# A change to a kernel

A Trainium2 kernel in raw Bass. Each change is traced through the code before it is run; then its result is given, and at the end why.

## The inputs

From the reference program:

~~~python
kernel_name = 'mk_gnn_resnorm_d4_gnn_r32_69cb88'
~~~

The reference program's inputs, by name, type and shape:

~~~text
x: float32 [3125, 128]
src: int32 [103125]
dst: int32 [103125]
edge_weight: float32 [103125]
L0_gnn_weight: float32 [128, 128]
L0_gnn_b: float32 [128]
L1_gnn_W: float32 [128, 128]
L1_gnn_att_src: float32 [4, 32]
L1_gnn_att_dst: float32 [4, 32]
L1_gnn_gat_bias: float32 [128]
L1_gnn_skip_W: float32 [128, 128]
L1_gnn_skip_b: float32 [128]
L1_gnn_ln_g: float32 [128]
L1_gnn_ln_b: float32 [128]
L2_gnn_Wq: float32 [128, 128]
L2_gnn_Wk: float32 [128, 128]
L2_gnn_Wv: float32 [128, 128]
L2_gnn_Wo: float32 [128, 128]
L3_gnn_w1_l: float32 [128, 256]
L3_gnn_w1_r: float32 [128, 256]
L3_gnn_b1: float32 [256]
L3_gnn_w2_l: float32 [256, 128]
L3_gnn_w2_r: float32 [256, 128]
L3_gnn_b2: float32 [128]
~~~

## The kernel

This version passes the check below. Parts that the changes do not touch are left out, as marked.

~~~python
from contextlib import ExitStack
import concourse.bass as bass
from concourse import mybir
F32 = mybir.dt.float32
BF16 = mybir.dt.bfloat16
I32 = mybir.dt.int32
I16 = mybir.dt.int16
ALU = mybir.AluOpType
ACT = mybir.ActivationFunctionType
AX_X = mybir.AxisListType.X
P = 128
N = 3125
D = 128
E = 103125
NT = -(-N // P)
NP = NT * P
REST = N - (NT - 1) * P
BANK = 512
CW = 400
NCW = NP // CW
HALF = NP // 2
HB = NCW // 2
UN = 5
HEADS = 4
PAIR = 64
C = D // HEADS
# ... lines 27 to 49 left out
EPS_LN = 1e-5
# ... lines 51 to 58 left out
        self.L0_gnn_weight = ins["L0_gnn_weight"]
        self.L0_gnn_b = ins["L0_gnn_b"]
        self.L1_gnn_W = ins["L1_gnn_W"]
        self.L1_gnn_att_src = ins["L1_gnn_att_src"]
        self.L1_gnn_att_dst = ins["L1_gnn_att_dst"]
# ... lines 64 to 78 left out
class NormBuffers:
    def __init__(self, sb, layer):
        self.s6 = sb(f"{layer}_ln_s6", [P, NT, 6])
        self.mean = sb(f"{layer}_ln_mean", [P, NT])
        self.dif = sb(f"{layer}_ln_dif", [P, NT])
        self.var = sb(f"{layer}_ln_var", [P, NT])
        self.root = sb(f"{layer}_ln_root", [P, NT])
def edge_tables(nc, k):
    with ExitStack() as ctx:
        def sb(name, shape, dt=F32):
            return ctx.enter_context(nc.sbuf_tensor(name, shape, dt))
        def sem(name):
            return ctx.enter_context(nc.semaphore(name))
# ... lines 92 to 95 left out
        pair = sb("pair", [P, ECT, P, 2])
# ... lines 97 to 104 left out
        ones = sb("ones", [P, P])
# ... lines 106 to 117 left out
        own = sb("own", [P, WT, 2 * P])
# ... lines 119 to 125 left out
        end = sb("end", [P, WT])
        crowd = sb("crowd", [P, WT])
        first = sb("first", [P, WT])
        more = sb("more", [P, WT])
        past = sb("past", [P, WT])
        before = sb("before", [P, WT])
        nought = sb("nought", [P, 2 * (NP - ROWS) * NP // P])
        ps = ctx.enter_context(nc.psum_tensor("ps_tab", [P, 8, BANK], F32))
# ... lines 134 to 141 left out
        block = ctx.enter_context(nc.Block())
# ... lines 143 to 147 left out
        BW = BT * P
# ... lines 149 to 219 left out
            def step(ins):
                count[0] += 1
                ins.then_inc(dve_done, 1)
                dve.wait_ge(dve_done, count[0])
# ... lines 224 to 365 left out
def build_matrices(nc, k):
    with ExitStack() as ctx:
        def sb(name, shape, dt=F32):
            return ctx.enter_context(nc.sbuf_tensor(name, shape, dt))
        def sem(name):
            return ctx.enter_context(nc.semaphore(name))
# ... lines 372 to 375 left out
        ps = ctx.enter_context(nc.psum_tensor("bm_ps", [P, 8, BANK], F32))
        used, lows, made, copied, redo_step, redo_made, redo_used, redo_copied, redo_stored = map(
            sem, ("bm_used", "bm_lows", "bm_made", "bm_copied", "bm_redo_step", "bm_redo_made", "bm_redo_used",
                  "bm_redo_copied", "bm_redo_stored"))
        stored = [[sem(f"bm_stored{s}{h}") for h in range(2)] for s in range(2)]
        block = ctx.enter_context(nc.Block())
        WHY = "the tables' ranges lie inside the columns"
        BANKS = 4
        PER_BANK = LW // BANKS
# ... lines 385 to 387 left out
        MOST = LAPS * LW * NCH
# ... lines 389 to 517 left out
def tile_columns(t, width=D, per_bank=4):
    return t // per_bank, (t % per_bank) * width
def flat(ps, columns=NP):
    return ps[:, :, :].rearrange("p b c -> p (b c)")[:, 0:columns]
def tiles_of(ps):
    return flat(ps).rearrange("p (t d) -> p t d", d=D)
def project(pe, ps, left, weights):
    for t in range(NT):
        b, c = tile_columns(t)
        for n, (lt, w) in enumerate(zip(left, weights)):
            last = pe.matmul(ps[:, b, c:c + D], lt[:, t * P:(t + 1) * P], w, start=n == 0, stop=True,
                             skip_group_check=n > 0)
    return last
def turn(pe, ps, nodes, ident):
    for t in range(NT):
        b, c = tile_columns(t)
        last = pe.transpose(ps[:, b, c:c + P], nodes[:, t, :], ident)
    return last
# ... lines 536 to 538 left out
        last = pe.transpose(ps[:, b, c:c + P], feats[:, t * P:(t + 1) * P], ident)
# ... lines 540 to 545 left out
        self.eng, self.sem, self.n = eng, sem, 0
    def step(self, ins):
        self.n += 1
        ins.then_inc(self.sem, 1)
        self.eng.wait_ge(self.sem, self.n)
def normalise(dve, ch, b, src, dst, var_ready, root_ready, n):
    for t in range(NT):
        last = dve.bn_stats(b.s6[:, t, :], src[:, t, :])
# ... lines 554 to 560 left out
    dve.tensor_scalar(b.var[:], b.var[:], 1.0 / D, EPS_LN, ALU.mult, ALU.add).then_inc(var_ready, 1)
    dve.wait_ge(root_ready, 2 * n - 1)
    ch.step(dve.reciprocal(b.root[:], b.root[:]))
    ch.step(dve.scalar_tensor_tensor(b.mean[:], b.mean[:], -1.0, b.root[:], ALU.mult, ALU.mult))
    dve.sem_inc(var_ready, 1)
    wide = [P, SPLIT, D]
    src, dst = src[:, 0:SPLIT], dst[:, 0:SPLIT]
    ch.step(dve.tensor_tensor(dst, src, b.root[:, 0:SPLIT].unsqueeze(2).to_broadcast(wide), ALU.mult))
    ch.step(dve.tensor_tensor(dst, dst, b.mean[:, 0:SPLIT].unsqueeze(2).to_broadcast(wide), ALU.add))
    dve.wait_ge(root_ready, 2 * n)
def normalise_rest(act, b, src, dst, var_ready, root_ready, n):
    act.wait_ge(var_ready, 2 * n - 1)
    act.activation(b.root[:], b.var[:], ACT.Sqrt).then_inc(root_ready, 1)
    act.wait_ge(var_ready, 2 * n)
# ... lines 575 to 619 stand in the diff
    rows = matrix.rearrange("(t p) c -> t p c", p=P)
    with sp.Fori(0, NT // UN) as lap:
        for u in range(UN):
            t = lap * UN + u
# ... lines 624 to 635 stand in the diff
def mean_over_edges(nc, k, name, nodes, out_t, inv_deg, load_inv):
    with ExitStack() as ctx:
        def sem(what):
            return ctx.enter_context(nc.semaphore(f"{name}_{what}"))
        ring = ctx.enter_context(nc.sbuf_tensor(f"{name}_ring", [P, UN, NP], F32))
        left = ctx.enter_context(nc.sbuf_tensor(f"{name}_left", [P, UN, D], F32))
        counts = ctx.enter_context(nc.sbuf_tensor(f"{name}_counts", [P, UN, NP], BF16))
        parts = ctx.enter_context(nc.sbuf_tensor(f"{name}_parts", [P, UN, PARTS, D], BF16))
        ps = ctx.enter_context(nc.psum_tensor(f"{name}_ps", [P, 8, BANK], F32))
        loaded = [sem(f"loaded{u}") for u in range(UN)]
        left_ready, used, inv_in = sem("left_ready"), sem("used"), sem("inv_in")
        opened = sem("opened")
        rounded = sem("rounded")
        split = sem("split")
        block = ctx.enter_context(nc.Block())
# ... lines 651 to 657 left out
        def _(sp):
            load_tiles(sp, k.count_sr, ring, used, loaded)
            if load_inv:
                sp.dma_start(inv_deg[:], k.inv_deg_d.partition_broadcast(P)).then_inc(inv_in, 16)
        @block.gpsimd
        def _(pool):
            with pool.Fori(0, NT // UN) as lap:
                for u in range(UN):
# ... lines 666 to 669 left out
                    own = ring[:, u, bass.ds(t * P, P)]
# ... lines 671 to 695 left out
        def _(dve):
            def few():
                with dve.Fori(0, NT // UN) as lap:
                    for u in range(UN):
                        t = lap * UN + u
                        dve.wait_ge(left_ready, t + 1)
                        for i in range(PARTS):
                            dve.tensor_copy(parts[:, u, i, :], left[:, u, :]).then_inc(split, 1)
# ... lines 704 to 709 left out
                        dve.tensor_copy(counts[:, u, :], ring[:, u, :]).then_inc(rounded, 1)
# ... lines 711 to 713 left out
            dve.wait_ge(used, UN + NT)
            if load_inv:
# ... lines 716 to 812 stand in the diff
        def sem(name):
            return ctx.enter_context(nc.semaphore(name))
        TWO = 2
        WIDE = TWO * P
        SUPERS = -(-NT // TWO)
        LAST = SUPERS - 1
        RINGS = 6
        BLOCKS = 2
        PIECES = -(-NT // BLOCKS)
# ... lines 822 to 827 stand in the diff
        src_rows = sb("gr_src_rows", [P, HEADS, NP])
# ... lines 829 to 835 stand in the diff
        floor_u = sb("gr_floor_u", [P, HEADS, TWO])
        lift_u = sb("gr_lift_u", [P, HEADS, TWO])
        out_t = sb("gr_out_t", [P, P])
# ... lines 839 to 844 stand in the diff
         held_sp) = map(
            sem, ("gr_set_up", "gr_looped", "gr_masked", "gr_bests", "gr_small", "gr_ranged", "gr_turned", "gr_raised",
                  "gr_weighed", "gr_summed", "gr_drained", "gr_joined", "gr_kept", "gr_turned_n", "gr_taken_n",
                  "gr_stored", "gr_held", "gr_opened", "gr_levelled", "gr_held_sp"))
        node_stored = [sem(f"gr_node_stored{i}") for i in range(TWO)]
        block = ctx.enter_context(nc.Block())
        counts_out = k.count_sr.rearrange("(b p) c -> p b c", p=P)
        both = k.ident[0:ROWS, :].rearrange("p (q c) -> p q c", c=PAIR)[:, :, 0:C + 1]
        def need(eng, what, value):
            if not isinstance(value, int) or value > 0:
                eng.wait_ge(what, value)
        def is_super(g, which):
            return isinstance(g, int) and g == which
# ... lines 858 to 861 left out
        def each_super(eng, work):
            work(0)
            with eng.Fori(1, LAST - 1) as g:
                work(g)
            work(LAST - 1)
            work(LAST)
# ... lines 868 to 874 left out
        def _(sp):
# ... lines 876 to 882 left out
            def super_tile(g):
# ... lines 884 to 887 left out
                if not is_super(g, LAST):
                    for j in range(width(g + 1)):
                        load(g + 1, j)
                hold(sp, taken_n, counts_done(g), held_sp)
                w = width(g) * P
# ... lines 893 to 898 stand in the diff
            store_node(LAST, HEADS - 1)
            sp.wait_ge(stored, SUPERS * 16)
            for i in range(TWO):
                sp.wait_ge(node_stored[i], SUPERS * TWO * 16)
# ... lines 903 to 917 stand in the diff
                    pe.wait_ge(ranged, u + 1)
                    need(pe, raised, u * PIECES)
# ... lines 920 to 930 left out
            def turn_counts(g, part):
                first, blocks = ((0, CUT), (CUT, CUT), (2 * CUT, 1))[part]
# ... lines 933 to 976 left out
            def super_tile(g):
                for h in range(HEADS):
# ... lines 979 to 986 left out
                    if h == HEADS - 1 and not is_super(g, LAST):
# ... lines 988 to 990 left out
                    if before:
                        join(g0, h0)
# ... lines 993 to 1012 stand in the diff
                gather_chunk(LAST, HEADS - 1, i)
            join(LAST, HEADS - 1)
        @block.scalar
        def _(act):
            def mask(g, j):
                act.wait_ge(looped, g * TWO + (j + 1))
                need(act, bests, g * (2 * HEADS) - (1 - j))
                act.activation(closed[:, j], count[:, j], ACT.Relu, scale=-BIG, bias=big[:]).then_inc(masked, 1)
# ... lines 1021 to 1050 left out
            def super_tile(g):
                for h in range(HEADS):
# ... lines 1053 to 1061 left out
                    if h == 1 and not is_super(g, LAST):
                        for j in range(width(g + 1)):
                            mask(g + 1, j)
                    if h == HEADS - 1 and not is_super(g, LAST):
# ... lines 1066 to 1092 stand in the diff
                hold(dve, masked, g * TWO + (j + 1), held)
                done = g * (2 * HEADS) + (width(g) * h + j)
                if not isinstance(done, int) or done:
                    hold(dve, bests, done, held)
                n = columns(g)
                dve.tensor_tensor_reduce(out=unread[:, 0:n], in0=src_rows[:, h, 0:n],
                                         in1=closed[:, j, 0:n], scale=1.0, scalar=FLOOR, op0=ALU.subtract, op1=ALU.max,
                                         accum_out=best_u[:, h % TWO, j:j + 1]).then_inc(bests, 1)
            def level(g, pair):
                w = width(g)
                hs = slice(TWO * pair, TWO * pair + TWO)
                at = bass.ds(g * TWO, w)
                a_d8 = cols[:, HEADS + TWO * pair:HEADS + TWO * pair + TWO, at]
# ... lines 1106 to 1111 stand in the diff
                dve.scalar_tensor_tensor(top, top, 0.2, top, ALU.mult, ALU.max).then_inc(small, 1)
                dve.wait_ge(small, done + 2)
                dve.scalar_tensor_tensor(floor_u[:, hs, 0:w], top, -1.25, a_d2, ALU.mult, ALU.add).then_inc(small, 1)
                dve.wait_ge(small, done + 3)
                dve.tensor_tensor(lift_u[:, hs, 0:w], floor_u[:, hs, 0:w], a_d8, ALU.add).then_inc(levelled, 1)
# ... lines 1117 to 1140 left out
            def super_tile(g):
                for h in range(HEADS):
# ... lines 1143 to 1148 left out
                    if g2 is not None:
                        best(g2, h2, 0)
                    weigh_first(g, h)
                    if g2 is not None:
                        if width(g2) > 1:
# ... lines 1154 to 1162 stand in the diff
def finish_gat(nc, k):
    with ExitStack() as ctx:
        def sb(name, shape, dt=F32):
            return ctx.enter_context(nc.sbuf_tensor(name, shape, dt))
        def sem(name):
            return ctx.enter_context(nc.semaphore(name))
        XT = sb("fg_xt", [P, NP])
        node = sb("fg_node", [P, HEADS, NT, C + 1])
        inv = sb("fg_inv", [P, HEADS * NT])
        T = sb("fg_t", [P, NT, D])
# ... lines 1173 to 1176 left out
        ps = ctx.enter_context(nc.psum_tensor("fg_ps", [P, 8, BANK], F32))
        loaded, turned, copied, projected, chain, var_ready, root_ready = map(
            sem, ("fg_loaded", "fg_turned", "fg_copied", "fg_projected", "fg_chain", "fg_var", "fg_root"))
        block = ctx.enter_context(nc.Block())
        @block.sync
        def _(sp):
            sp.dma_start(node[:].rearrange("p h t c -> p h (t c)"), k.node_d).then_inc(loaded, 16)
            sp.dma_start(w[:], k.L1_gnn_skip_W).then_inc(loaded, 16)
            for n, v in enumerate((k.L1_gnn_gat_bias, k.L1_gnn_skip_b, k.L1_gnn_ln_g, k.L1_gnn_ln_b)):
                sp.dma_start(vecs[:, n], v.partition_broadcast(P)).then_inc(loaded, 16)
        @block.tensor
        def _(pe):
            turn(pe, ps, k.X, k.ident[:]).then_inc(turned, 1)
            pe.wait_ge(copied, 1)
            pe.wait_ge(loaded, 96)
            project(pe, ps, [XT], [w[:]]).then_inc(projected, 1)
        @block.scalar
        def _(act):
            act.wait_ge(turned, 1)
            act.activation(XT[:], flat(ps), ACT.Copy).then_inc(copied, 1)
            normalise_rest(act, b, T, T, var_ready, root_ready, 1)
            normalise_rest(act, b, T, k.X, var_ready, root_ready, 2)
# ... lines 1199 to 1218 left out
def attention_project(nc, k, QN, KT):
    with ExitStack() as ctx:
        wq = ctx.enter_context(nc.sbuf_tensor("ap_wq", [D, D], F32))
        wk = ctx.enter_context(nc.sbuf_tensor("ap_wk", [D, D], F32))
        ps = ctx.enter_context(nc.psum_tensor("ap_ps", [P, 8, BANK], F32))
        loaded = ctx.enter_context(nc.semaphore("ap_loaded"))
        turned = ctx.enter_context(nc.semaphore("ap_turned"))
        flipped = ctx.enter_context(nc.semaphore("ap_flipped"))
        made = ctx.enter_context(nc.semaphore("ap_made"))
        copied = ctx.enter_context(nc.semaphore("ap_copied"))
        block = ctx.enter_context(nc.Block())
        @block.sync
        def _(sp):
            sp.dma_start(wq[:], k.L2_gnn_Wq).then_inc(loaded, 16)
            sp.dma_start(wk[:], k.L2_gnn_Wk).then_inc(loaded, 16)
# ... lines 1234 to 1253 left out
        def _(dve):
            dve.wait_ge(turned, 1)
            dve.tensor_copy(k.XT[:, 4 * BANK:NP], flat(ps)[:, 4 * BANK:NP]).then_inc(flipped, 1)
            for b in range(NCW):
                dve.wait_ge(made, NCW + b + 1)
                dve.tensor_copy(KT[:, b * CW:(b + 1) * CW], ps[:, b, 0:CW])
def attend_rows(nc, k, QN, KT, acc_t, z, deg):
    with ExitStack() as ctx:
        def sb(name, shape, dt=F32):
            return ctx.enter_context(nc.sbuf_tensor(name, shape, dt))
        def sem(name):
            return ctx.enter_context(nc.semaphore(name))
        RING = 4
        PIECES = ((4, 0, 4), (5, 4, 4), (6, 8, 4), (4, 12, 4), (5, 16, 4), (6, 20, 4), (4, 24, 1))
# ... lines 1268 to 1271 left out
        left = sb("ar_left", [P, RING, P])
# ... lines 1273 to 1279 left out
        ps = ctx.enter_context(nc.psum_tensor("ar_ps", [P, 8, BANK], F32))
        loaded = [sem(f"ar_loaded{u}") for u in range(RING)]
# ... lines 1282 to 1284 left out
        block = ctx.enter_context(nc.Block())
# ... lines 1286 to 1294 left out
        def _(sp):
            def load(t, u, lap):
                sp.wait_ge(weighed, t * 2 + 2)
                load_rows(sp, counts[:, u, :], k.count_rs, t).then_inc(loaded[u], 16)
            each_tile_of(sp, load)
        @block.gpsimd
        def _(pool):
            pool.memset(big[:], BIG).then_inc(big_set, 1)
            def copy(t, u, lap):
                pool.wait_ge(scored, t * 2 + 2)
                pool.tensor_copy(left[:, u, :], QN[:, bass.ds(t * P, P)]).then_inc(left_ready, 1)
            each_tile_of(pool, copy)
# ... lines 1307 to 1358 left out
            def mask(t, u, lap):
                act.wait_ge(loaded[u], lap * 16 + 16)
                act.wait_ge(bounds, t * 2 + 1)
                act.activation(closed[:, u % 2], counts[:, u, :], ACT.Relu, scale=-BIG, bias=big[:]).then_inc(masked, 1)
# ... lines 1363 to 1414 left out
            def measure(t, u):
                dve.tensor_reduce(deg[:, bass.ds(t, 1)], counts[:, u % RING, :], AX_X, ALU.add)
# ... lines 1417 to 1439 left out
        def sb(name, shape, dt=F32):
            return ctx.enter_context(nc.sbuf_tensor(name, shape, dt))
        def sem(name):
            return ctx.enter_context(nc.semaphore(name))
# ... lines 1444 to 1451 left out
        T = sb("fa_t", [P, NT, D])
        b = NormBuffers(sb, "att")
        ps = ctx.enter_context(nc.psum_tensor("fa_ps", [P, 8, BANK], F32))
        loaded, joined, copied, projected, chain, var_ready, root_ready, x_ready, x_turned = map(
            sem, ("fa_loaded", "fa_joined", "fa_copied", "fa_projected", "fa_chain", "fa_var", "fa_root", "fa_x",
                  "fa_turned"))
        deg_ready, deg_turned, deg_copied, stored = map(sem, ("fa_deg_ready", "fa_deg_turned", "fa_deg_copied",
                                                               "fa_stored"))
        block = ctx.enter_context(nc.Block())
        @block.sync
        def _(sp):
            sp.dma_start(wv[:], k.L2_gnn_Wv).then_inc(loaded, 16)
            sp.dma_start(wo[:], k.L2_gnn_Wo).then_inc(loaded, 16)
            sp.wait_ge(deg_copied, 1)
            sp.dma_start(k.inv_deg_d.rearrange("(t p) -> t p", p=P), inv_t[:]).then_inc(stored, 16)
            sp.wait_ge(stored, 16)
# ... lines 1468 to 1510 left out
        def sb(name, shape, dt=F32):
            return ctx.enter_context(nc.sbuf_tensor(name, shape, dt))
        def sem(name):
            return ctx.enter_context(nc.semaphore(name))
# ... lines 1515 to 1521 left out
        ps = ctx.enter_context(nc.psum_tensor("sh_ps", [P, 8, BANK], F32))
        loaded, made, hid, y_made, y_out, own_made = map(
            sem, ("sh_loaded", "sh_made", "sh_hid", "sh_y_made", "sh_y_out", "sh_own_made"))
        block = ctx.enter_context(nc.Block())
# ... lines 1526 to 1555 left out
        def _(dve):
            dve.wait_ge(y_made, 1)
            dve.tensor_copy(Y[:], tiles_of(ps)).then_inc(y_out, 1)
# ... lines 1559 to 1569 left out
        def sb(name, shape, dt=F32):
            return ctx.enter_context(nc.sbuf_tensor(name, shape, dt))
        def sem(name):
            return ctx.enter_context(nc.semaphore(name))
        T = sb("fs_t", [P, NT, D])
        b = NormBuffers(sb, "sage")
        ps = ctx.enter_context(nc.psum_tensor("fs_ps", [P, 8, BANK], F32))
        chain, z_ready, gated, turned, var_ready, root_ready, x_ready, stored = map(
            sem, ("fs_chain", "fs_z", "fs_gated", "fs_turned", "fs_var", "fs_root", "fs_x", "fs_stored"))
        block = ctx.enter_context(nc.Block())
# ... lines 1580 to 1588 left out
        def _(act):
            act.wait_ge(z_ready, 1)
            act.activation(agg[:], agg[:], ACT.Sigmoid).then_inc(gated, 1)
            normalise_rest(act, b, T, T, var_ready, root_ready, 1)
        @block.tensor
        def _(pe):
            pe.wait_ge(gated, 1)
            turn_back(pe, ps, agg, k.ident[:]).then_inc(turned, 1)
        @block.sync
        def _(sp):
            sp.wait_ge(x_ready, 1)
            sp.dma_start(k.out[0:(NT - 1) * P, :].rearrange("(t p) d -> p t d", p=P), T[:, 0:NT - 1, :]
                         ).then_inc(stored, 16)
            sp.dma_start(k.out[(NT - 1) * P:N, :], T[0:REST, NT - 1, :]).then_inc(stored, 16)
            sp.wait_ge(stored, 32)
# ... lines 1604 to 1608 left out
        def _(pool):
            pool.sem_clear(range(min(free), max(free) + 1))
def program(nc, ins, out):
    k = Kernel(ins, out)
    def dram(name, shape, dt=F32):
        return nc.dram_tensor(name, shape, dt, kind="Internal").ap()
# ... lines 1615 to 1620 left out
    k.weight_rs = by_part[1]
# ... lines 1622 to 1624 left out
    with ExitStack() as ctx:
        def sb(name, shape, dt=F32):
            return ctx.enter_context(nc.sbuf_tensor(name, shape, dt))
        k.X = sb("X", [P, NT, D])
        k.ident = sb("ident", [P, P])
        k.zeros = sb("zeros", [P, CW], BF16)
        with ExitStack() as edges:
            def esb(name, shape, dt=F32):
                return edges.enter_context(nc.sbuf_tensor(name, shape, dt))
            k.chunk_in = [ctx.enter_context(nc.semaphore(f"chunk_in{b}")) for b in range(BATCHES)]
            k.own_in = [ctx.enter_context(nc.semaphore(f"own_in{b}")) for b in range(BATCHES)]
# ... lines 1636 to 1644 left out
            edge_tables(nc, k)
            build_matrices(nc, k)
        deg = sb("deg", [P, NT])
# ... lines 1648 to 1661 stand in the diff
        with (nc.sbuf_tensor("QN", [P, NP], F32) as QN, nc.sbuf_tensor("KT", [P, NP], F32) as KT,
              nc.sbuf_tensor("acc_t", [P, NP], F32) as acc_t, nc.sbuf_tensor("att_z", [P, NT, 2], F32) as z):
# ... lines 1664 to 1667 left out
        with (nc.sbuf_tensor("inv_deg", [P, NP], F32) as inv_deg, nc.sbuf_tensor("Y", [P, NT, D], F32) as Y,
              nc.sbuf_tensor("own_t", [P, NP], F32) as own_t, nc.sbuf_tensor("agg3", [P, NP], F32) as agg):
# ... lines 1670 to 1692 left out
~~~

## The check

Each version is built for the chip and then run in the instruction-level simulator with its race detector on. The run must end, and the outputs must be finite and agree with the reference within bounds. A version can fail by a data race, a semaphore race, a deadlock, NaN or inf, wrong values, a read of memory that it has not written, or a refusal by the build. The simulator fills memory that was never written with NaN and refuses most reads of bytes that still belong to an earlier tile.

## Change 1, to the kernel above

~~~diff
--- before.py
+++ after.py
@@ -575,45 +575,6 @@
     for t in range(SPLIT, NT):
         last = act.activation(dst[:, t], src[:, t], ACT.Identity, scale=b.root[:, t:t + 1], bias=b.mean[:, t:t + 1])
     last.then_inc(root_ready, 1)
-def aggregate(nc, k, name, matrix, nodes, out_t):
-    with ExitStack() as ctx:
-        ring = ctx.enter_context(nc.sbuf_tensor(f"{name}_ring", [P, UN, NP], F32))
-        left = ctx.enter_context(nc.sbuf_tensor(f"{name}_left", [P, UN, D], F32))
-        ps = ctx.enter_context(nc.psum_tensor(f"{name}_ps", [P, 8, BANK], F32))
-        loaded = [ctx.enter_context(nc.semaphore(f"{name}_loaded{u}")) for u in range(UN)]
-        left_ready = ctx.enter_context(nc.semaphore(f"{name}_left_ready"))
-        used = ctx.enter_context(nc.semaphore(f"{name}_used"))
-        block = ctx.enter_context(nc.Block())
-        @block.sync
-        def _(sp):
-            with sp.Fori(0, NT // UN) as lap:
-                for u in range(UN):
-                    t = lap * UN + u
-                    sp.wait_ge(used, t + 1)
-                    load_rows(sp, ring[:, u, :], matrix, t).then_inc(loaded[u], 16)
-        @block.gpsimd
-        def _(pool):
-            copy_left(pool, nodes, left, used, left_ready)
-        @block.tensor
-        def _(pe):
-            open_sums(pe, k, ps)
-            pe.sem_inc(used, UN)
-            with pe.Fori(0, NT // UN) as lap:
-                for u in range(UN):
-                    pe.wait_ge(loaded[u], lap * 16 + 16)
-                    pe.wait_ge(left_ready, lap * UN + (u + 1))
-                    for b in range(NCW):
-                        last = pe.matmul(ps[:, b, 0:CW], left[:, u, :], ring[:, u, b * CW:(b + 1) * CW],
-                                         start=False, stop=True, skip_group_check=True)
-                    last.then_inc(used, 1)
-        @block.scalar
-        def _(act):
-            act.wait_ge(used, UN + NT)
-            act.activation(out_t[:, 0:HALF].rearrange("p (b c) -> p b c", c=CW), ps[:, 0:HB, 0:CW], ACT.Copy)
-        @block.vector
-        def _(dve):
-            dve.wait_ge(used, UN + NT)
-            dve.tensor_copy(out_t[:, HALF:NP].rearrange("p (b c) -> p b c", c=CW), ps[:, HB:NCW, 0:CW])
 def load_rows(sp, tile, matrix, t):
     return sp.dma_start(tile.rearrange("p (t h l) -> p t h l", t=1, l=SL), matrix[:, bass.ds(t, 1)])
 def load_tiles(sp, matrix, ring, used, loaded):
@@ -624,12 +585,6 @@
             sp.wait_ge(used, t + 1)
             sp.dma_start(ring[:, u, :].unsqueeze(1), rows[bass.ds(t, 1)].rearrange("t p c -> p t c")
                          ).then_inc(loaded[u], 16)
-def copy_left(pool, nodes, left, used, left_ready):
-    with pool.Fori(0, NT // UN) as lap:
-        for u in range(UN):
-            t = lap * UN + u
-            pool.wait_ge(used, t + 1)
-            pool.tensor_copy(left[:, u, :].unsqueeze(1), nodes[:, bass.ds(t, 1), :]).then_inc(left_ready, 1)
 def open_sums(pe, k, ps):
     for b in range(NCW):
         pe.matmul(ps[:, b, 0:CW], k.zeros[:, 0:P], k.zeros[:, 0:CW], start=True, stop=True)
@@ -716,97 +671,7 @@
                 dve.wait_ge(inv_in, 16)
             dve.tensor_tensor(out_t[:].rearrange("p (b c) -> p b c", c=CW), ps[:, :, 0:CW],
                               inv_deg[:].rearrange("p (b c) -> p b c", c=CW), ALU.mult)
-def finish_gcn(nc, k, agg):
-    with ExitStack() as ctx:
-        def sb(name, shape, dt=F32):
-            return ctx.enter_context(nc.sbuf_tensor(name, shape, dt))
-        def sem(name):
-            return ctx.enter_context(nc.semaphore(name))
-        w = sb("gcn_w", [D, D])
-        bias = sb("gcn_bias", [P, D])
-        T = sb("gcn_t", [P, NT, D])
-        b = NormBuffers(sb, "gcn")
-        ps = ctx.enter_context(nc.psum_tensor("gcn_ps", [P, 8, BANK], F32))
-        loaded, projected, chain, var_ready, root_ready, x_ready, x_turned = map(
-            sem, ("gcn_loaded", "gcn_projected", "gcn_chain", "gcn_var", "gcn_root", "gcn_x", "gcn_turned"))
-        block = ctx.enter_context(nc.Block())
-        @block.sync
-        def _(sp):
-            sp.dma_start(w[:], k.L0_gnn_weight).then_inc(loaded, 16)
-            sp.dma_start(bias[:], k.L0_gnn_b.partition_broadcast(P)).then_inc(loaded, 16)
-        @block.tensor
-        def _(pe):
-            pe.wait_ge(loaded, 32)
-            project(pe, ps, [agg], [w[:]]).then_inc(projected, 1)
-            pe.wait_ge(x_ready, 1)
-            turn(pe, ps, k.X, k.ident[:]).then_inc(x_turned, 1)
-        @block.vector
-        def _(dve):
-            ch = Chain(dve, chain)
-            dve.wait_ge(projected, 1)
-            ch.step(dve.tensor_tensor(T[:], tiles_of(ps), bias[:].unsqueeze(1).to_broadcast([P, NT, D]), ALU.add))
-            ch.step(dve.scalar_tensor_tensor(T[:], T[:], 0.0, k.X[:], ALU.max, ALU.add))
-            normalise(dve, ch, b, T[:], k.X[:], var_ready, root_ready, 1)
-            dve.sem_inc(x_ready, 1)
-        @block.scalar
-        def _(act):
-            normalise_rest(act, b, T, k.X, var_ready, root_ready, 1)
-            act.wait_ge(x_turned, 1)
-            act.activation(k.XT[:, 0:NP], flat(ps), ACT.Copy)
-def gat_project(nc, k, heads, cols, watt):
-    with ExitStack() as ctx:
-        def sb(name, shape, dt=F32):
-            return ctx.enter_context(nc.sbuf_tensor(name, shape, dt))
-        def sem(name):
-            return ctx.enter_context(nc.semaphore(name))
-        w = sb("gat_w", [D, D])
-        att = sb("gat_att", [P, 2, HEADS, C])
-        mixed = sb("gat_mixed", [P, 2, HEADS, C])
-        ps = ctx.enter_context(nc.psum_tensor("gatp_ps", [P, 8, BANK], F32))
-        loaded, ones, watt_ready, projected, copied = map(
-            sem, ("gp_loaded", "gp_ones", "gp_watt", "gp_projected", "gp_copied"))
-        chain = sem("gp_chain")
-        block = ctx.enter_context(nc.Block())
-        @block.sync
-        def _(sp):
-            sp.dma_start(w[:], k.L1_gnn_W).then_inc(loaded, 16)
-            for s, a in ((0, k.L1_gnn_att_src), (1, k.L1_gnn_att_dst)):
-                sp.dma_start(att[:, s].rearrange("p h c -> p (h c)"), a.rearrange("h c -> (h c)").partition_broadcast(P)
-                             ).then_inc(loaded, 16)
-        @block.gpsimd
-        def _(pool):
-            pool.memset(heads[:], 1.0).then_inc(ones, 1)
-        @block.tensor
-        def _(pe):
-            pe.wait_ge(loaded, 48)
-            project(pe, ps, [k.XT], [w[:]]).then_inc(projected, 1)
-            pe.wait_ge(watt_ready, 1)
-            for t in range(NT):
-                last = pe.matmul(ps[:, 7, t * 8:(t + 1) * 8], k.XT[:, t * P:(t + 1) * P], watt[:], start=True,
-                                 stop=True, skip_group_check=True)
-            last.then_inc(projected, 1)
-        @block.vector
-        def _(dve):
-            ch = Chain(dve, chain)
-            dve.wait_ge(loaded, 48)
-            for s in range(2):
-                ch.step(dve.tensor_tensor(mixed[:, s], w[:].rearrange("p (h c) -> p h c", c=C), att[:, s], ALU.mult))
-            dve.tensor_reduce(watt[:], mixed[:].rearrange("p s h c -> p (s h) c"), AX_X, ALU.add
-                              ).then_inc(watt_ready, 1)
-            dve.wait_ge(projected, 2)
-            parts = ps[:, 7, 0:8 * NT].rearrange("p (t k) -> p t k", k=2 * HEADS)
-            for n, (first, factor) in enumerate(((0, 0.2), (HEADS, 0.8), (HEADS, 0.2))):
-                last = dve.tensor_scalar(cols[:, n * HEADS:(n + 1) * HEADS].rearrange("p k t -> p t k"),
-                                         parts[:, :, first:first + HEADS], factor, None, ALU.mult)
-            last.then_inc(copied, 1)
-        @block.scalar
-        def _(act):
-            act.wait_ge(projected, 1)
-            act.wait_ge(ones, 1)
-            for h in range(HEADS):
-                last = act.activation(heads[:, h, :, 0:C], tiles_of(ps)[:, :, h * C:(h + 1) * C], ACT.Copy)
-            last.then_inc(copied, 1)
-def gat_rows(nc, k, heads, cols, watt, e):
+def gcn_gat_rows(nc, k, heads, cols, e):
     with ExitStack() as ctx:
         def sb(name, shape, dt=F32):
             return ctx.enter_context(nc.sbuf_tensor(name, shape, dt))
@@ -822,6 +687,12 @@
         CUT = RINGS * BLOCKS
         ROWS = PAIR + C + 1
         FLOOR = -1.0e29
+        WIDTH = D + 3 * HEADS
+        GROUPS = ((0, 12), (12, 20), (20, 25))
+        PLACES = (((0, 0, 3), (1, 3, 3), (2, 6, 3), (7, 9, 3)), ((0, 12, 3), (1, 15, 3), (2, 18, 2)),
+                  ((4, 20, 3), (5, 23, 2)))
+        PER_BANK = BANK // P
+        TURNS = NT // PER_BANK + 1
         count = sb("gr_count", [P, TWO, NP])
         closed = sb("gr_closed", [P, TWO, NP], BF16)
         big = sb("gr_big", [P, 1])
@@ -829,7 +700,22 @@
         count_t = sb("gr_count_t", [P, NT, WIDE])
         r = sb("gr_r", [P, TWO, NP])
         wide_watt = sb("gr_wide_watt", [P, HEADS, P])
-        XT = e[:].rearrange("p t c -> p (t c)")[:, 0:NP]
+        e_flat = e[:].rearrange("p t c -> p (t c)")
+        XT = e_flat[:, 0:NP]
+        HT = e_flat[:, NP:2 * NP]
+        agg = r[:, 0, :]
+        T = r[:, 1, :].rearrange("p (t d) -> p t d", d=D)
+        left = e_flat[:, 0:UN * D].rearrange("p (u d) -> p u d", d=D)
+        att = e_flat[:, UN * D:(UN + 2) * D].rearrange("p (s h c) -> p s h c", s=2, c=C)
+        mixed = e_flat[:, (UN + 2) * D:(UN + 4) * D].rearrange("p (s h c) -> p s h c", s=2, c=C)
+        ring = [src_rows[:, u, :] for u in range(HEADS)] + [
+            count_t[:].rearrange("p t c -> p (t c)")[:, 0:NP]]
+        gcn_w = sb("gr_gcn_w", [D, D])
+        gcn_bias = sb("gr_gcn_bias", [D, 1])
+        mixing = sb("gr_mixing", [D, WIDTH])
+        watt = sb("gr_watt", [P, 2 * HEADS])
+        eps = sb("gr_eps", [P, 1])
+        norm = NormBuffers(sb, "gcn")
         unread = sb("gr_unread", [P, NP], BF16)
         best_u = sb("gr_best_u", [P, TWO, TWO])
         peak = sb("gr_peak", [P, TWO, TWO])
@@ -839,6 +725,12 @@
         node = sb("gr_node", [P, TWO, TWO * (C + 1)])
         ps = ctx.enter_context(nc.psum_tensor("gr_ps", [P, 8, BANK], F32))
         spread, rows_made, rows_kept = map(sem, ("gr_spread", "gr_rows_made", "gr_rows_kept"))
+        gcn_in = [sem(f"gr_gcn_in{u}") for u in range(UN)]
+        (weights_in, gcn_left, gcn_used, sums_by_act, sums_by_dve, layered, rectified, turned_h, normed, var_ready,
+         root_ready, x_ready, x_turned, xt_out, headed, heads_out, watt_step, padded) = map(
+            sem, ("gr_weights_in", "gr_gcn_left", "gr_gcn_used", "gr_sums_by_act", "gr_sums_by_dve", "gr_layered",
+                  "gr_rectified", "gr_turned_h", "gr_normed", "gr_var", "gr_root", "gr_x_ready", "gr_x_turned",
+                  "gr_xt_out", "gr_headed", "gr_heads_out", "gr_watt_step", "gr_padded"))
         loaded = [sem(f"gr_loaded{j}") for j in range(TWO)]
         (set_up, looped, masked, bests, small, ranged, turned, raised, weighed, summed, drained, joined, kept, turned_n,
          taken_n, stored, held, opened, levelled,
@@ -893,6 +785,16 @@
                 sp.dma_start(counts_out[:, :, bass.ds(g * WIDE, w)], count_t[:, :, 0:w]).then_inc(stored, 16)
                 for h in range(HEADS - 1):
                     store_node(g, h)
+            sp.dma_start(gcn_w[:], k.L0_gnn_weight).then_inc(weights_in, 16)
+            sp.dma_start(gcn_bias[:], k.L0_gnn_b.rearrange("(p a) -> p a", a=1)).then_inc(weights_in, 16)
+            sp.dma_start(mixing[:, 0:D], k.L1_gnn_W).then_inc(weights_in, 16)
+            for s, a in ((0, k.L1_gnn_att_src), (1, k.L1_gnn_att_dst)):
+                sp.dma_start(att[:, s].rearrange("p h c -> p (h c)"), a.rearrange("h c -> (h c)").partition_broadcast(P)
+                             ).then_inc(weights_in, 16)
+            with sp.Fori(0, NT // UN) as lap:
+                for u in range(UN):
+                    sp.wait_ge(gcn_used, lap * UN + (u + 1))
+                    load_rows(sp, ring[u], k.weight_rs, lap * UN + u).then_inc(gcn_in[u], 16)
             load(0, 0)
             load(0, 1)
             each_super(sp, super_tile)
@@ -903,15 +805,62 @@
         @block.gpsimd
         def _(pool):
             pool.memset(big[:], BIG).then_inc(set_up, 1)
-            pool.memset(r[:, :, N:NP], 0.0).then_inc(set_up, 1)
+            pool.memset(eps[:], EPS_LN).then_inc(set_up, 1)
+            pool.memset(heads[:], 1.0).then_inc(set_up, 1)
+            with pool.Fori(0, NT // UN) as lap:
+                for u in range(UN):
+                    t = lap * UN + u
+                    pool.wait_ge(gcn_used, t + 1)
+                    pool.tensor_copy(left[:, u, :].unsqueeze(1), k.X[:, bass.ds(t, 1), :]).then_inc(gcn_left, 1)
             def super_tile(g):
                 for j in range(width(g)):
                     pool.wait_ge(loaded[j], g * 16 + 16)
                     own = count[:, j, bass.ds((g * TWO + j) * P, P)]
                     pool.tensor_tensor(own, own, k.ident[:], ALU.add).then_inc(looped, 1)
-            each_super(pool, super_tile)
+            super_tile(0)
+            pool.wait_ge(layered, NCW)
+            pool.wait_ge(x_ready, len(GROUPS))
+            pool.memset(r[:, :, N:NP], 0.0).then_inc(padded, 1)
+            with pool.Fori(1, LAST - 1) as g:
+                super_tile(g)
+            super_tile(LAST - 1)
+            super_tile(LAST)
         @block.tensor
         def _(pe):
+            def gcn_sums():
+                open_sums(pe, k, ps)
+                pe.sem_inc(gcn_used, UN)
+                with pe.Fori(0, NT // UN) as lap:
+                    for u in range(UN):
+                        pe.wait_ge(gcn_in[u], lap * 16 + 16)
+                        pe.wait_ge(gcn_left, lap * UN + (u + 1))
+                        for b in range(NCW):
+                            last = pe.matmul(ps[:, b, 0:CW], left[:, u, :], ring[u][:, b * CW:(b + 1) * CW],
+                                             start=False, stop=True, skip_group_check=True)
+                        last.then_inc(gcn_used, 1)
+            def gcn_layer(b):
+                pe.wait_ge(sums_by_dve if b // 2 % 2 else sums_by_act, b // 4 + 1)
+                pe.matmul(ps[:, b, 0:CW], gcn_w[:], agg[:, b * CW:(b + 1) * CW], start=True, stop=True
+                          ).then_inc(layered, 1)
+            def turn_h(j):
+                pe.wait_ge(rectified, min(NCW, -(-BANK * (j + 1) // CW)))
+                for t in range(PER_BANK * j, min(NT, PER_BANK * (j + 1))):
+                    last = pe.transpose(ps[:, j, t % PER_BANK * P:(t % PER_BANK + 1) * P], HT[:, t * P:(t + 1) * P],
+                                        k.ident[:])
+                last.then_inc(turned_h, 1)
+            def turn_x(n):
+                pe.wait_ge(x_ready, n + 1)
+                for t in range(*GROUPS[n]):
+                    b, c = tile_columns(t)
+                    last = pe.transpose(ps[:, b, c:c + P], k.X[:, t, :], k.ident[:])
+                last.then_inc(x_turned, 1)
+            def mix(n):
+                pe.wait_ge(xt_out, n + 1)
+                for b, first, tiles in PLACES[n]:
+                    for i in range(tiles):
+                        last = pe.matmul(ps[:, b, i * WIDTH:(i + 1) * WIDTH], XT[:, (first + i) * P:(first + i + 1) * P],
+                                         mixing[:], start=True, stop=True)
+                last.then_inc(headed, 1)
             def turn_piece(g, h, i):
                 u = g * HEADS + h
                 if i == 0:
@@ -993,20 +942,53 @@
                     if h == 0:
                         last_counts(g)
                     gather_first(g, h)
-            def source_rows(h):
+            def source_rows(h, half):
+                need(pe, rows_kept, 2 * h + half - 1)
+                for b in range(HB):
+                    c = half * HALF + b * CW
+                    last = pe.matmul(ps[:, half * HB + b, 0:CW], wide_watt[:, h, :], XT[:, c:c + CW], start=True,
+                                     stop=True)
+                last.then_inc(rows_made, 1)
+            gcn_sums()
+            pe.wait_ge(weights_in, 5 * 16)
+            for b in range(3):
+                gcn_layer(b)
+            turn_h(0)
+            gcn_layer(3)
+            turn_h(1)
+            gcn_layer(4)
+            turn_h(2)
+            gcn_layer(5)
+            gcn_layer(6)
+            turn_h(3)
+            gcn_layer(7)
+            for j in range(4, TURNS):
+                turn_h(j)
+            turn_x(0)
+            pe.wait_ge(spread, 1)
+            mix(0)
+            turn_x(1)
+            pe.wait_ge(xt_out, 2)
+            pe.wait_ge(heads_out, 1)
+            source_rows(0, 0)
+            turn_x(2)
+            pe.wait_ge(xt_out, 3)
+            source_rows(0, 1)
+            pe.wait_ge(rows_kept, 1)
+            mix(1)
+            pe.wait_ge(rows_kept, 2)
+            mix(2)
+            pe.wait_ge(heads_out, 2)
+            source_rows(1, 0)
+            pe.wait_ge(heads_out, 3)
+            source_rows(1, 1)
+            for h in range(2, HEADS):
                 for half in range(2):
-                    need(pe, rows_kept, 2 * h + half - 1)
-                    for b in range(HB):
-                        c = half * HALF + b * CW
-                        last = pe.matmul(ps[:, half * HB + b, 0:CW], wide_watt[:, h, :], XT[:, c:c + CW], start=True,
-                                         stop=True)
-                    last.then_inc(rows_made, 1)
-            pe.wait_ge(spread, 1)
-            for h in range(HEADS):
-                source_rows(h)
+                    source_rows(h, half)
             pe.wait_ge(rows_kept, 2 * HEADS)
             pe.matmul(ps[:, 7, 0:P], k.zeros[:, 0:P], k.zeros[:, 0:P], start=True, stop=True).then_inc(opened, 1)
-            pe.wait_ge(set_up, 2)
+            pe.wait_ge(set_up, 3)
+            pe.wait_ge(padded, 1)
             first_counts(0)
             each_super(pe, super_tile)
             for i in range(RINGS, PIECES):
@@ -1066,27 +1048,97 @@
                         take_counts(g + 1, 0)
                     if before:
                         keep(g0, h0)
-            act.wait_ge(set_up, 2)
+            def keep_rows(h, half):
+                act.wait_ge(rows_made, 2 * h + half + 1)
+                act.activation(src_rows[:, h, half * HALF:(half + 1) * HALF].rearrange("p (b c) -> p b c", c=CW),
+                               ps[:, half * HB:(half + 1) * HB, 0:CW], ACT.Copy).then_inc(rows_kept, 1)
+            def take_sums(piece):
+                cut = slice(2 * piece * CW, 2 * (piece + 1) * CW)
+                act.activation(agg[:, cut].rearrange("p (b c) -> p b c", c=CW), ps[:, 2 * piece:2 * piece + 2, 0:CW],
+                               ACT.Copy).then_inc(sums_by_act, 1)
+            def deviate(n):
+                tiles = slice(*GROUPS[n])
+                act.wait_ge(var_ready, n + 1)
+                act.activation(norm.root[:, tiles], norm.var[:, tiles], ACT.Sqrt, scale=1.0 / D, bias=eps[:]
+                               ).then_inc(root_ready, 1)
+            def take_x(n):
+                first, end = GROUPS[n]
+                act.wait_ge(x_turned, n + 1)
+                act.activation(XT[:, first * P:end * P], flat(ps)[:, first * P:end * P], ACT.Copy).then_inc(xt_out, 1)
+            def take_heads(n):
+                act.wait_ge(headed, n + 1)
+                for b, first, tiles in PLACES[n]:
+                    own = slice(first, first + tiles)
+                    mixed = ps[:, b, 0:tiles * WIDTH].rearrange("p (s w) -> p s w", w=WIDTH)
+                    act.activation(heads[:, :, own, 0:C].rearrange("p h s c -> p s h c"),
+                                   mixed[:, :, 0:D].rearrange("p s (h c) -> p s h c", c=C), ACT.Copy)
+                    last = act.activation(cols[:, :, own].rearrange("p k s -> p s k"), mixed[:, :, D:WIDTH], ACT.Copy)
+                last.then_inc(heads_out, 1)
+            act.wait_ge(set_up, 3)
+            act.wait_ge(watt_step, 3)
             act.activation(wide_watt[:], watt[:, 0:HEADS].unsqueeze(2).to_broadcast([P, HEADS, P]), ACT.Copy, scale=0.8
                            ).then_inc(spread, 1)
-            def keep_rows(h):
+            act.wait_ge(gcn_used, UN + NT)
+            take_sums(0)
+            take_sums(2)
+            for b in range(NCW):
+                act.wait_ge(layered, b + 1)
+                act.activation(HT[:, b * CW:(b + 1) * CW], ps[:, b, 0:CW], ACT.Relu, bias=gcn_bias[:]).then_inc(rectified, 1)
+            deviate(0)
+            mask(0, 0)
+            take_x(0)
+            deviate(1)
+            take_heads(0)
+            mask(0, 1)
+            take_x(1)
+            deviate(2)
+            keep_rows(0, 0)
+            take_x(2)
+            keep_rows(0, 1)
+            take_heads(1)
+            take_heads(2)
+            for h in range(1, HEADS):
                 for half in range(2):
-                    act.wait_ge(rows_made, 2 * h + half + 1)
-                    act.activation(src_rows[:, h, half * HALF:(half + 1) * HALF].rearrange("p (b c) -> p b c", c=CW),
-                                   ps[:, half * HB:(half + 1) * HB, 0:CW], ACT.Copy).then_inc(rows_kept, 1)
-            keep_rows(0)
-            mask(0, 0)
-            mask(0, 1)
-            for h in range(1, HEADS):
-                keep_rows(h)
+                    keep_rows(h, half)
             act.wait_ge(opened, 1)
+            act.wait_ge(heads_out, len(GROUPS))
             take_counts(0, 0)
             each_super(act, super_tile)
             drain(LAST, HEADS - 1)
             keep(LAST, HEADS - 1)
         @block.vector
         def _(dve):
-            dve.wait_ge(set_up, 2)
+            def take_sums(piece):
+                cut = slice(2 * piece * CW, 2 * (piece + 1) * CW)
+                dve.tensor_copy(agg[:, cut].rearrange("p (b c) -> p b c", c=CW), ps[:, 2 * piece:2 * piece + 2, 0:CW]
+                                ).then_inc(sums_by_dve, 1)
+            def add_x(n):
+                first, end = GROUPS[n]
+                dve.wait_ge(turned_h, -(-end // PER_BANK))
+                steps.step(dve.tensor_tensor(T[:, first:end], tiles_of(ps)[:, first:end], k.X[:, first:end], ALU.add))
+            def measure(n):
+                first, end = GROUPS[n]
+                own = slice(first, end)
+                for t in range(first, end):
+                    last = dve.bn_stats(norm.s6[:, t, :], T[:, t, :])
+                steps.step(last)
+                dve.tensor_tensor(norm.mean[:, own], norm.s6[:, own, 1], norm.s6[:, own, 4], ALU.add)
+                dve.tensor_tensor(norm.dif[:, own], norm.s6[:, own, 1], norm.s6[:, own, 4], ALU.subtract)
+                steps.step(dve.tensor_tensor(norm.var[:, own], norm.s6[:, own, 2], norm.s6[:, own, 5], ALU.add))
+                steps.step(dve.scalar_tensor_tensor(norm.dif[:, own], norm.dif[:, own], D / 4.0, norm.dif[:, own], ALU.mult,
+                                                    ALU.mult))
+                dve.tensor_tensor(norm.var[:, own], norm.var[:, own], norm.dif[:, own], ALU.add).then_inc(var_ready, 1)
+            def scale(n):
+                first, end = GROUPS[n]
+                own = slice(first, end)
+                dve.wait_ge(root_ready, n + 1)
+                steps.step(dve.reciprocal(norm.root[:, own], norm.root[:, own]))
+                steps.step(dve.scalar_tensor_tensor(norm.mean[:, own], norm.mean[:, own], -0.5, norm.root[:, own], ALU.mult,
+                                                    ALU.mult))
+                for t in range(first, end):
+                    last = dve.tensor_scalar(k.X[:, t, :], T[:, t, :], norm.root[:, t:t + 1], norm.mean[:, t:t + 1],
+                                             ALU.mult, ALU.add)
+                last.then_inc(x_ready, 1)
             def best(g, h, j):
                 if is_super(g, 0):
                     hold(dve, rows_kept, 2 * h + 2, held)
@@ -1106,6 +1158,8 @@
                 a_d2 = cols[:, 2 * HEADS + TWO * pair:2 * HEADS + TWO * pair + TWO, at]
                 top = peak[:, :, 0:w]
                 done = (g * TWO + pair) * 3
+                if is_super(g, 0) and pair == 0:
+                    dve.wait_ge(heads_out, len(GROUPS))
                 dve.wait_ge(bests, g * (2 * HEADS) + (TWO * w * pair + TWO * w))
                 dve.tensor_tensor(top, best_u[:, :, 0:w], a_d8, ALU.add).then_inc(small, 1)
                 dve.wait_ge(small, done + 1)
@@ -1154,9 +1208,35 @@
                             best(g2, h2, 1)
                         if h2 % TWO:
                             level(g2, h2 // TWO)
-            for h in range(TWO):
-                for j in range(TWO):
-                    best(0, h, j)
+            steps = Chain(dve, normed)
+            dve.wait_ge(weights_in, 5 * 16)
+            for s in range(2):
+                last = dve.tensor_tensor(mixed[:, s], mixing[:, 0:D].rearrange("p (h c) -> p h c", c=C), att[:, s], ALU.mult
+                                         ).then_inc(watt_step, 1)
+            dve.wait_ge(watt_step, 2)
+            dve.tensor_reduce(watt[:], mixed.rearrange("p s h c -> p (s h) c"), AX_X, ALU.add).then_inc(watt_step, 1)
+            dve.wait_ge(watt_step, 3)
+            for n, (first, factor) in enumerate(((0, 0.2), (HEADS, 0.8), (HEADS, 0.2))):
+                at = D + n * HEADS
+                last = dve.tensor_scalar(mixing[:, at:at + HEADS], watt[:, first:first + HEADS], factor, None, ALU.mult)
+            steps.step(last)
+            dve.wait_ge(gcn_used, UN + NT)
+            take_sums(1)
+            take_sums(3)
+            add_x(0)
+            measure(0)
+            add_x(1)
+            scale(0)
+            measure(1)
+            add_x(2)
+            scale(1)
+            measure(2)
+            scale(2)
+            dve.wait_ge(padded, 1)
+            best(0, 0, 0)
+            best(0, 0, 1)
+            best(0, 1, 0)
+            best(0, 1, 1)
             level(0, 0)
             each_super(dve, super_tile)
             weigh_rest(LAST, HEADS - 1)
@@ -1648,14 +1728,8 @@
         k.many = sb("many", [1, 1], I32)
         with (nc.sbuf_tensor("heads", [P, HEADS, NT, C + 1], F32) as heads,
               nc.sbuf_tensor("att_cols", [P, 3 * HEADS, NT], F32) as cols,
-              nc.sbuf_tensor("att_watt", [P, 2 * HEADS], F32) as watt,
               nc.sbuf_tensor("exponentials", [P, NT, 2 * P], F32) as e):
-            k.XT = e[:].rearrange("p t c -> p (t c)")[:, 0:NP]
-            with nc.sbuf_tensor("agg0", [P, NP], F32) as agg:
-                aggregate(nc, k, "agg_gcn", k.weight_rs, k.X, agg)
-                finish_gcn(nc, k, agg)
-            gat_project(nc, k, heads, cols, watt)
-            gat_rows(nc, k, heads, cols, watt, e)
+            gcn_gat_rows(nc, k, heads, cols, e)
         finish_gat(nc, k)
         k.XT = sb("XT", [P, NP])
         clear_semaphores(nc)
~~~

### Trace

1. Hunks in order.
- Removes `aggregate` and `copy_left`, with their `ring`, `left`, PSUM and semaphores.
- Removes `finish_gcn` and `gat_project`; renames `gat_rows`.
- Adds `WIDTH` = 140, `GROUPS`, `PLACES`, `PER_BANK` = 4, `TURNS` = 7.
- Aliases: `XT`, `HT`, `left`, `att`, `mixed` in `e`; `agg`, `T` in `r`; `ring` in `src_rows` and `count_t`. Small new buffers.
- 23 new semaphores.
- Sync: five DMAs on `weights_in`, ring loads on `gcn_in[u]`.
- GpSimd: memsets of `eps` and `heads`, copies to `left`, pad memset moved behind waits, `padded`.
- TensorE: `gcn_sums`, `gcn_layer`, `turn_h`, `turn_x`, `mix`, `source_rows(h, half)`, new order.
- ScalarE: `take_sums`, Relu, `deviate`, `take_x`, `take_heads`, `keep_rows`.
- VectorE: `add_x`, `measure`, `scale`, a wait in `level`, the `watt` chain; `dve.wait_ge(set_up, 2)` removed.
- `program`: one call.

2. Aliases in `e_flat` (25 × 256 = 6400 columns). `left` is 0:640, `att` 640:896, `mixed` 896:1152, `XT` 0:3200, `HT` 3200:6400. Does `take_x(0)` overwrite `XT[0:1536]` while those are read? It waits `x_turned` 1, after `x_ready` 1, after `dve.wait_ge(gcn_used, 30)` and `steps.step(last)` of the `watt` chain. All readers are finished.

3. Ring: slot `u` reloads after `gcn_used ≥ t+1`. With 5 initial credits, t = 5 needs 6, given by the last matmul of tile 0; t = 24 needs 25, given by tile 19. The final value is 30 = `UN + NT`. The Trainium skill, "TensorE: Matmul & The Clock Gate", states that matmuls complete in program order, so one increment on the last is sound. `weights_in` is only waited at its full 80. `keep_rows` writes `src_rows` only after ScalarE waited for 30.

4. `gcn_layer(b)`: banks 0, 1 need `sums_by_act` 1 (piece 0); banks 2, 3 `sums_by_dve` 1 (piece 1); banks 4, 5 `sums_by_act` 2 (piece 2); banks 6, 7 `sums_by_dve` 2 (piece 3). Each wait covers both the bank overwritten and the `agg` columns read.

5. `turn_h(j)` waits `rectified ≥ min(8, ceil(512(j+1)/400))`: 2, 3, 4, 6, 7, 8, 8. Bank j needs Relu j done, j+1 increments: covered in every case. Does PE wait on a layer not yet issued? `turn_h(0)` follows layers 0 to 2, `turn_h(2)` needs 4 after layer 4, `turn_h(3)` needs 6 after layer 6. No cycle arises. Concurrent Relus read higher banks.

6. `add_x(0)` waits `turned_h` 3 and reads tiles 0 to 11, banks 0 to 2. `add_x(1)` waits 5, banks 3 and 4. `add_x(2)` waits 7, tiles 20 to 24, banks 5 and 6. VectorE order: `add_x(0)`, `add_x(1)`, `scale(0)` (x_ready 1), `add_x(2)`, `scale(1)` (x_ready 2), `scale(2)` (x_ready 3). Each `add_x` is a `steps.step`, so it is complete before the next `x_ready`.

7. `turn_x(0)` writes banks 0 to 2 after x_ready 1: `add_x(0)` is done. `mix(0)` waits `xt_out` 1, writes banks 0, 1, 2, 7 (3 × 140 = 420 columns, within 512). Bank 7 was last read by Relu 7, covered by `rectified` 8 in `turn_h(5)`. `add_x(2)` may run then, in banks 5 and 6 only. `turn_x(1)` writes banks 3 and 4 while `take_heads(0)` reads 0, 1, 2, 7: disjoint.

8. `source_rows(0, 0)` writes banks 0 to 3 after `xt_out` 2 and `heads_out` 1; it reads `XT[0:1600]`, tiles up to 12, written by then. `turn_x(2)` writes banks 5 and 6 after x_ready 3 while `keep_rows(0, 0)` reads 0 to 3. `source_rows(0, 1)` writes banks 4 to 7 after `xt_out` 3. `mix(1)` (banks 0 to 2) waits `rows_kept` 1; `mix(2)` (banks 4, 5) waits `rows_kept` 2. `source_rows(1, 0)` waits `heads_out` 2, `source_rows(1, 1)` waits 3. Every bank handover has its wait.

9. `mixing[:, D:WIDTH]` is written by three `tensor_scalar`s and read by `mix(0)`, ordered through `steps.step(last)`, x_ready 1, `x_turned` 1, `xt_out` 1. Several `start=True` matmuls share a bank, but none accumulates, so clearing written-bits is harmless. Scaling the columns before the product gives the same `cols` as before.

10. Deadlock check on ScalarE order: `deviate(0)` needs `measure(0)`, which needs `turned_h` 3, available. `mask(0, 0)` needs `looped` 1: sync issues `load(0, 0)` after its ring loop, GpSimd runs `super_tile(0)` after its copy loop; both loops end before `gcn_used` 30. `take_x(0)` needs `scale(0)`, after `deviate(0)`. `deviate(1)` needs `measure(1)`, after `scale(0)`. `take_x(1)` needs `scale(1)`, after `deviate(1)`. `deviate(2)`, then `scale(2)`, then `take_x(2)`. Each wait is met by earlier work. The body of `load` is left out.

11. Pad memset `r[:, :, N:NP]` overlaps `agg` (bank 7 columns 2800:3200) and `T` tile 24. It waits `layered` 8 and `x_ready` 3, the last readers. The writers are ordered through `sums_by_dve` 2 into `layered` 8 and the `steps` chain. PE and VectorE wait `padded`. GpSimd's `super_tile(1)` follows, needing nothing circular.

12. Normalisation: `mean` = sum of two half means, `var` = M2 sums plus D/4 · dif², then Sqrt with `scale=1/D`, `bias=eps`; the factor -0.5 halves `mean`. The formula is consistent. Same-engine hazards: `dif` is read after `steps.step` on the later `var` write; `mean` is read in `scale` after further steps; `var` in place follows its stepped write. The Trainium skill, "PSUM — Partial Sum Buffer", calls the ScalarE and VectorE queues strict FIFO; the covered writes carry the increment on the last instruction of a run, with a semaphore wait between writer and reader, which the Trainium skill, "VectorE: DVE Perf Modes", names as removing stale reads. `k.X` writes in `scale(n)` follow GpSimd's reads through `gcn_left` and `gcn_used` 30, and `add_x(n)` through its step. `eps` and `heads` are covered by `act.wait_ge(set_up, 3)`, the full count.

13. Bias and Relu now apply in the transposed layout: `gcn_w.T @ agg` puts features on partitions, so `gcn_bias` of shape [128, 1] fits. `turn_h` restores node layout, and `add_x` adds the residual as before.

14. `cols` in `level(0, 0)` waits `heads_out` 3; ScalarE waits the same on itself before the main loop. PE reads of `heads` come after `rows_kept` 8, later on ScalarE than `take_heads(2)`. `count_t` as ring slot 4 is rewritten by `take_counts(0, 0)`, long after 30. The removed VectorE `set_up` wait is replaced by `padded`.

15. Space: new buffers add about 512 + 560 + 32 + 1000 bytes plus padding per partition, while `watt` moves. Semaphores grow by 23 here while 20 go elsewhere.

16. Every traced handover closes on a printed wait, counts match, and the arithmetic agrees with the removed code. The riskiest new access is `mix(0)` writing bank 7 and banks 0 to 2 amid `add_x(2)` and the Relus, closed by `pe.wait_ge(xt_out, n + 1)` and the `rectified` wait of `turn_h(5)`. Residual risk lies in SBUF space and the omitted main-loop lines. The forecast is a pass.

Verdict before the run: it passes the check (chance of passing: 71 in 100).

### Result

The version passed the check.

## Why change 1 passed

A near version failed with a data race:

~~~text
PsumBankConflict: PSUM bank conflict (core 0): Activation READ(gr_ps) and the earlier DVE READ(gr_ps) both use PSUM bank 0, partitions 0-31, and nothing orders them: the earlier instruction is DVE instruction #436 and engine Activation is only synchronized with DVE instructions through #414.
Prior Instruction I-5270 : DVE TensorCopy wait:S[gr_headed]>=1 out=[dt.float32@att_cols_set:[[300, 128], [1, 3], [25, 12]]] in=[dt.float32@gr_ps_set+128:[[4096, 128], [140, 3], [1, 12]]] 
[cut]
~~~

From that version to this one (the hunks that bear on the fault; 5 others are left out):

~~~diff
--- before.py
+++ after.py
@@ -1072,7 +1069,9 @@
                 act.wait_ge(headed, n + 1)
                 for b, first, tiles in PLACES[n]:
-                    last = act.activation(heads[:, :, first:first + tiles, 0:C].rearrange("p h s c -> p s h c"),
-                                          ps[:, b, 0:tiles * WIDTH].rearrange("p (s w) -> p s w", w=WIDTH)[:, :, 0:D]
-                                          .rearrange("p s (h c) -> p s h c", c=C), ACT.Copy)
+                    own = slice(first, first + tiles)
+                    mixed = ps[:, b, 0:tiles * WIDTH].rearrange("p (s w) -> p s w", w=WIDTH)
+                    act.activation(heads[:, :, own, 0:C].rearrange("p h s c -> p s h c"),
+                                   mixed[:, :, 0:D].rearrange("p s (h c) -> p s h c", c=C), ACT.Copy)
+                    last = act.activation(cols[:, :, own].rearrange("p k s -> p s k"), mixed[:, :, D:WIDTH], ACT.Copy)
                 last.then_inc(heads_out, 1)
             act.wait_ge(set_up, 3)
@@ -1141,10 +1140,4 @@
                                              ALU.mult, ALU.add)
                 last.then_inc(x_ready, 1)
-            def take_cols(n):
-                dve.wait_ge(headed, n + 1)
-                for b, first, tiles in PLACES[n]:
-                    last = dve.tensor_copy(cols[:, :, first:first + tiles].rearrange("p k t -> p t k"),
-                                           ps[:, b, 0:tiles * WIDTH].rearrange("p (t w) -> p t w", w=WIDTH)[:, :, D:WIDTH])
-                last.then_inc(cols_out, 1)
             def best(g, h, j):
                 if is_super(g, 0):
@@ -1239,11 +1232,8 @@
             scale(1)
             measure(2)
-            take_cols(0)
             scale(2)
             dve.wait_ge(padded, 1)
             best(0, 0, 0)
             best(0, 0, 1)
-            take_cols(1)
-            take_cols(2)
             best(0, 1, 0)
             best(0, 1, 1)
~~~

The place most exposed is the evacuation of the banks that `mix(n)` fills. Each bank holds two kinds of columns: `0:D` for `heads` and `D:WIDTH` for `cols`.

In this version `take_heads` reads both on ScalarE, ending with `last = act.activation(cols[:, :, own]...` and `last.then_inc(heads_out, 1)`. One engine reads the bank, and `pe.wait_ge(heads_out, 1)`, 2 and 3 hold back `source_rows`.

The near version gave the `cols` columns to VectorE in `take_cols`, behind `dve.wait_ge(headed, n + 1)`, the same wait that `take_heads` has. Both engines were ordered after TensorE and not against each other. The message names the VectorE side: I-5270 waits `gr_headed>=1`, writes `att_cols`, and reads 3 tiles at step 140, 12 columns from offset 128, which is `take_cols(0)` at place `(0, 0, 3)`. The ScalarE read of bank 0 is cut from the message; it is likely the first copy of `take_heads(0)`.

The rule comes from the Trainium skill, "PSUM — Partial Sum Buffer": two engines on one bank and quadrant collide, read against read and disjoint columns included. The message agrees. The passing kernel's `gat_project` split the same work safely because VectorE read bank 7 while ScalarE read banks 0 to 6. This version on the chip: not run.

The trace in hindsight. Steps 7 and 8 decided it by pairing each bank overwrite with its wait. Step 7 set `add_x(2)`, banks 5 and 6, against `mix(0)` but no step asked whether ScalarE and VectorE read one bank together, the near version's fault; step 16 ranked `mix(0)` riskiest instead.

Step 5 holds: `turn_h(2)` needs ceil(1536/400) = 4 increments, the Relus of layers 0 to 3, and it is issued after `gcn_layer(4)`.

Step 10 rested on the left-out `load`, step 14 on the left-out `take_counts` and the PE reads of `heads`. The result settles step 15: SBUF space and the semaphore count were accepted by the build.

To carry over. When fused stages pack two results into one PSUM bank, list the ScalarE and VectorE readers of each bank and quadrant and check that they are one engine or are ordered against each other, directly or through another engine. A shared wait on the producing matmul does not order the two readers.
